# A change to a kernel

A Trainium2 kernel in raw Bass. Each change is traced through the code before it is run; then its result is given, and at the end why.

## The inputs

From the reference program:

~~~python
kernel_name = 'mk_vit_tower_d1_tok_img256_r4_a9f777'
~~~

The reference program's inputs, by name, type and shape:

~~~text
x: float32 [16, 1, 128, 512]
L0_tok_W: float32 [64, 64]
L0_tok_b: float32 [64]
L0_tok_pos_embed: float32 [1, 1024, 64]
L0_attn_kln_weight: float32 [8, 1, 8]
L0_attn_kln_bias: float32 [8, 1, 8]
L0_attn_vln_weight: float32 [8, 1, 8]
L0_attn_vln_bias: float32 [8, 1, 8]
L0_ffn_gate_w: float32 [64, 16]
L0_ffn_gate_b: float32 [16]
L0_ffn_w1: float32 [16, 64, 128]
L0_ffn_b1: float32 [16, 128]
L0_ffn_w2: float32 [16, 128, 64]
L0_ffn_b2: float32 [16, 64]
L0_ffn_gamma: float32 [64]
L0_ffn_beta: float32 [64]
~~~

## The kernel

This version passes the check below. Parts that the changes do not touch are left out, as marked.

~~~python
from contextlib import ExitStack
import concourse.bass as bass
from concourse import mybir
F32 = mybir.dt.float32
U32 = mybir.dt.uint32
ALU = mybir.AluOpType
ACT = mybir.ActivationFunctionType
AX_X = mybir.AxisListType.X
P = 128
B = 16
N = 1024
T = N // P
C = 64
# ... lines 14 to 17 left out
FH = 128
UN = P // NE
CHUNKS = FH // UN
W = 512
TILES = N // W
TT = W // P
STEP = CHUNKS * TILES
BANKS = 7
GRING = STEP
RRING = 4
EPS = 1e-5
TURN = 8
# ... lines 30 to 36 stand in the diff
    return g // TURN * len(POOL_SLOTS) + sum(x <= g % TURN for x in POOL_SLOTS)
def dve_gated(g):
    return g + 1 - pool_gated(g)
def has(batch):
    return 0 <= batch < B
def tower(nc, patches, tok_w, pos, vectors, kv_weight, kv_bias, per_row, w1, w2, b2, fixed, gates_turned,
          tokens_mem, x_mem, y_mem, embed_mem, out):
    with ExitStack() as ctx:
        def sb(name, shape, dt=F32):
            return ctx.enter_context(nc.sbuf_tensor(name, shape, dt))
        def sem(name):
            return ctx.enter_context(nc.semaphore(name))
        fixed_sb = sb("fixed_sb", [P, 2 * P + NE + T + 1])
        eye = fixed_sb[:, 0:P]
# ... lines 51 to 66 left out
        b1s = sb("b1s", [P, CHUNKS])
        w1f = sb("w1f", [P, CHUNKS * P])
        w2f = sb("w2f", [P, CHUNKS * C])
        nw2m = sb("nw2m", [P, CHUNKS])
        w2s = sb("w2s", [P, CHUNKS * C])
# ... lines 72 to 79 stand in the diff
        b2x = sb("b2x", [P, C])
        b2y = sb("b2y", [P, C])
        one8 = sb("one8", [P, T])
        epsc = sb("epsc", [P, 1])
        warm = sb("warm", [P, 1])
        xin = [sb(f"xin{i}", [P, W]) for i in range(2)]
# ... lines 86 to 98 left out
        den = sb("den", [P, GROUPS])
        rden = sb("rden", [P, GROUPS])
        naug = sb("naug", [P, T, C + 1])
        hcen = sb("hcen", [P, T * C])
        ht = sb("ht", [P, W])
        ht32 = sb("ht32", [P, T * C])
        e32 = sb("e32", [P, W])
        emb = sb("emb", [P, T * C])
        x32 = sb("x32", [P, T * C])
        y32 = sb("y32", [P, W])
        f = sb("f", [P, T * C])
# ... lines 110 to 112 left out
        am = sb("am", [P, 2 * C])
# ... lines 114 to 123 left out
        xs = [sb(f"xs{i}", [P, W]) for i in range(2)]
# ... lines 125 to 141 left out
        rl = [sb(f"rl{i}", [P, W]) for i in range(RRING)]
        hg = [sb(f"hg{i}", [P, W]) for i in range(GRING)]
        yt = sb("yt", [P, W])
# ... lines 145 to 159 left out
        ps = [ctx.enter_context(nc.psum_tensor(f"ps{i}", [P, W], F32)) for i in range(BANKS)]
        py = ctx.enter_context(nc.psum_tensor("py", [P, W], F32))
        pos_in, embed_in, ffn_in = sem("pos_in"), sem("embed_in"), sem("ffn_in")
# ... lines 163 to 170 stand in the diff
        embedded, h_ready, sums_ready, hmean_ready, mean1_ready = (
            sem(x) for x in ("embedded", "h_ready", "sums_ready", "hmean_ready", "mean1_ready"))
        sum1_ready, hc_ready, sq1_ready, hss_ready, sqt_ready, ss1_ready, std1_ready, hstd_ready = (
            sem(x) for x in ("sum1_ready", "hc_ready", "sq1_ready", "hss_ready", "sqt_ready",
                             "ss1_ready", "std1_ready", "hstd_ready"))
        rstd1_ready, den_ready, rden_ready, n_ready, hcen_ready = (
            sem(x) for x in ("rstd1_ready", "den_ready", "rden_ready", "n_ready", "hcen_ready"))
        ht_turned, ht_copied = sem("ht_turned"), sem("ht_copied")
        m_done, m_copied, t_done, t_copied, kv_done, am0_ready, am_ready = (
            sem(x) for x in ("m_done", "m_copied", "t_done", "t_copied", "kv_done", "am0_ready",
                             "am_ready"))
        attended, osc_ready, h2_ready, halves_ready, stats_ready = (
            sem(x) for x in ("attended", "osc_ready", "h2_ready", "halves_ready", "stats_ready"))
        std2_ready, nmean2_ready, rstd2_ready, shift2_ready, xn_ready, hb_ready = (
            sem(x) for x in ("std2_ready", "nmean2_ready", "rstd2_ready", "shift2_ready", "xn_ready",
                             "hb_ready"))
        x_turned, xs_ready = sem("x_turned"), sem("xs_ready")
        biased_ready = sem("biased_ready")
        logits_done, logit_ready, top_ready, topi_ready, topf_ready, gap_ready, egap_ready = (
            sem(x) for x in ("logits_done", "logit_ready", "top_ready", "topi_ready", "topf_ready",
                             "gap_ready", "egap_ready"))
        gden_ready, wt1_ready, wt2_ready, hits_ready, gats_ready, gates_ready = (
            sem(x) for x in ("gden_ready", "wt1_ready", "wt2_ready", "hits_ready", "gats_ready",
                             "gates_ready"))
        spread_ready = sem("spread_ready")
        g_turned, g_copied = sem("g_turned"), sem("g_copied")
        gates32_ready, gates_out, gates_in = (sem(x) for x in ("gates32_ready", "gates_out", "gates_in"))
        s_done, relu_done = sem("s_done"), sem("relu_done")
        gated_dve, gated_pool = sem("gated_dve"), sem("gated_pool")
        y_pairs = sem("y_pairs")
        x0_ready = sem("x0_ready")
        e32_ready, e_out, e_in = sem("e32_ready"), sem("e_out"), sem("e_in")
        ht32_ready, x32_ready, y32_ready = (sem(x) for x in ("ht32_ready", "x32_ready", "y32_ready"))
        ht_out, x_out, y_out, ht_in, x_in, f_in = (
            sem(x) for x in ("ht_out", "x_out", "y_out", "ht_in", "x_in", "f_in"))
        yc_ready, ss3_ready, std3_ready = (sem(x) for x in ("yc_ready", "ss3_ready", "std3_ready"))
        rstd3_ready, yn_ready, yg_ready, res_ready = (
            sem(x) for x in ("rstd3_ready", "yn_ready", "yg_ready", "res_ready"))
        y_half, end_copied, end_turned, end_y_ready, end_sq_ready, end_ss_ready = (
            sem(x) for x in ("y_half", "end_copied", "end_turned", "end_y_ready", "end_sq_ready", "end_ss_ready"))
        end_std_ready, end_rstd_ready, end_yg_ready, end_res_ready = (
            sem(x) for x in ("end_std_ready", "end_rstd_ready", "end_yg_ready", "end_res_ready"))
# ... lines 213 to 216 left out
        def wait(eng, s, value):
            if value > 0:
                eng.wait_ge(s, value)
# ... lines 220 to 244 left out
        def _(sp):
# ... lines 246 to 257 left out
            def gates_from_memory(k, par):
                sp.wait_ge(gates_out, 16 * k)
                wait(sp, y_pairs, CHUNKS * (k - 1))
# ... lines 261 to 272 left out
            def tokens_from_memory(k):
                sp.wait_ge(ht_out, P // 32 * 16 * (k - 2))
                sp.wait_ge(attended, k)
                sp.dma_start(ht[:, :], tokens_mem[:, :]).then_inc(ht_in, 16)
# ... lines 277 to 313 left out
            sp.dma_start(b1s[:, :], per_row[:, NE:NE + CHUNKS]).then_inc(b1_in, 16)
# ... lines 315 to 352 left out
        def _(pool):
# ... lines 354 to 360 left out
            def center_tokens(k):
# ... lines 362 to 367 left out
                nc.gpsimd.tensor_tensor(blocks(hcen), blocks(h[k % 3]), per_block(nmean1),
                                        ALU.add).then_inc(hcen_ready, 1)
            def add_attention(k):
# ... lines 371 to 373 left out
                nc.gpsimd.tensor_tensor(h2[:, :], osc[:, :], h[k % 3][:, :], ALU.add).then_inc(h2_ready, 1)
# ... lines 375 to 378 left out
            def gate_sum(k):
                pool.wait_ge(egap_ready, k + 1)
                wait(pool, wt1_ready, k)
                nc.gpsimd.tensor_tensor(gden[:, :], egap[:, :], one8[:, :], ALU.add).then_inc(gden_ready, 1)
            def experts(buf):
                return buf[:, :].rearrange("p (t e) -> p t e", e=NE)
            def weigh_experts(k):
                pool.wait_ge(wt1_ready, k + 1)
                pool.wait_ge(hits_ready, k + 1)
                if k == 1:
                    pool.wait_ge(spread_ready, 2)
# ... lines 390 to 398 left out
                if k > 0:
                    nc.gpsimd.tensor_tensor(gates[:, :], gat1[:, :], gat2[:, :], ALU.add).then_inc(gates_ready, 1)
# ... lines 401 to 406 left out
            def add_beta(k):
                pool.wait_ge(h2_ready, k + 1)
                wait(pool, res_ready, k - 3)
                nc.gpsimd.tensor_tensor(blocks(hb[k % 4]), blocks(h2), over_blocks(bet),
                                        ALU.add).then_inc(hb_ready, 1)
# ... lines 412 to 416 left out
            def add_residual(k):
                pool.wait_ge(yg_ready, k + 1)
                wait(pool, stored, 16 * k)
                nc.gpsimd.tensor_tensor(res[:, :], yg[:, :], hb[k % 4][:, :], ALU.add).then_inc(res_ready, 1)
            def gate_chunk(s, par, q):
                g = STEP * s + q
                n = pool_gated(g)
                pool.wait_ge(relu_done, n)
                wait(pool, y_pairs, (g - GRING) // 2 + 1)
                if s == 0:
                    pool.wait_ge(g_copied, 2)
                else:
                    pool.wait_ge(gates_in, UN * 16 * s)
                nc.gpsimd.tensor_tensor(pairs(hg[g % GRING]), pairs(rl[n % RRING]), gates_of(par, q % TILES),
                                        ALU.mult).then_inc(gated_pool, 1)
            def bias_products():
                pool.wait_ge(w2_in, 16)
                pool.wait_ge(b1_in, 16)
                nc.gpsimd.tensor_tensor(wb[:, :].rearrange("p (n c) -> p n c", c=C),
# ... lines 436 to 471 stand in the diff
                if s == 0:
                    add_beta(1)
                if has(s + 2):
                    add_attention(s + 2)
                if has(s + 1):
                    exp_gap(s + 1)
                    gate_sum(s + 1)
# ... lines 479 to 486 stand in the diff
                    times_gamma(s - 1)
                    add_residual(s - 1)
# ... lines 489 to 492 left out
        def _(act):
# ... lines 494 to 498 left out
            def square_heads(k):
                act.wait_ge(hc_ready, k + 1)
# ... lines 501 to 506 left out
            def roots(k):
                act.wait_ge(ss1_ready, k + 1)
                wait(act, rstd1_ready, k)
                wait(act, den_ready, k)
                nc.scalar.activation(std1[:, :], ss1[:, :], ACT.Sqrt, bias=epsc[:, 0:1],
                                     scale=1.0 / C).then_inc(std1_ready, 1)
                act.wait_ge(hss_ready, k + 1)
                nc.scalar.activation(hstd[:, :], hss[:, :], ACT.Sqrt,
                                     scale=1.0 / (HD - 1)).then_inc(hstd_ready, 1)
            def copy_ht(k):
                act.wait_ge(ht_turned, k + 1)
                wait(act, attended, k)
                nc.scalar.activation(ht[:, :], ps[1][:, :], ACT.Copy).then_inc(ht_copied, 1)
            def copy_m(k):
                act.wait_ge(m_done, k + 1)
                nc.scalar.activation(maug[:, :], ps[5][0:C + 1, 0:C + 1], ACT.Copy).then_inc(m_copied, 1)
            def copy_t(k):
                act.wait_ge(t_done, k + 1)
                nc.scalar.activation(tm[:, :], ps[5][0:C + 1, 0:C], ACT.Copy).then_inc(t_copied, 1)
            def root_again(k):
                act.wait_ge(stats_ready, k + 1)
                wait(act, rstd2_ready, k)
                wait(act, shift2_ready, k)
                nc.scalar.activation(std2[:, :], stats2[:, :, 1], ACT.Sqrt,
                                     bias=epsc[:, 0:1]).then_inc(std2_ready, 1)
                nc.scalar.activation(nmean2[:, :], stats2[:, :, 0], ACT.Copy,
                                     scale=-1.0).then_inc(nmean2_ready, 1)
# ... lines 534 to 541 left out
                    last = nc.scalar.activation(xn[k % 3][:, block_of(t)], h2[:, block_of(t)], ACT.Identity,
                                                bias=shift2[:, t:t + 1], scale=rstd2[:, t:t + 1])
                last.then_inc(xn_ready, 1)
# ... lines 545 to 550 stand in the diff
                nc.scalar.activation(gates_of(par, half), pairs(ps[3 + half]), ACT.Copy).then_inc(g_copied, 1)
            def add_gate_bias_rows(k):
                act.wait_ge(logits_done, k + 1)
                nc.scalar.activation(ps[4][:, P:2 * P], ps[4][:, 0:P], ACT.Identity,
# ... lines 555 to 566 left out
            def scale_last(k):
                act.wait_ge(rstd3_ready, k + 1)
                wait(act, yg_ready, k)
                for t in range(T):
                    last = nc.scalar.activation(yn[:, block_of(t)], yc[:, block_of(t)], ACT.Copy,
                                                scale=rstd3[:, t:t + 1])
                last.then_inc(yn_ready, 1)
            def relu(s, q):
                g = STEP * s + q
                n = pool_gated(g)
                c = q // TILES
                act.wait_ge(s_done, g + 1)
                wait(act, gated_pool, n - RRING)
                nc.scalar.activation(rl[n % RRING][:, :], ps[bank_of(g)][:, :], ACT.Relu,
                                     bias=b1s[:, c:c + 1]).then_inc(relu_done, 1)
            def negate_b1():
                act.wait_ge(b1_in, 16)
                nc.scalar.activation(nb1[:, :], b1s[:, :], ACT.Copy, scale=-1.0).then_inc(nb1_ready, 1)
            def out_weight_means(first, last_c):
                if first == 0:
                    act.wait_ge(w2_in, 16)
                for c in range(first, last_c):
                    last = nc.scalar.activation(w2s[:, block_of(c)], w2f[:, block_of(c)], ACT.Copy, scale=-1.0 / C,
# ... lines 590 to 596 stand in the diff
                last.then_inc(centred, 1)
            square_heads(0)
            square_tokens(0)
            roots(0)
            copy_ht(0)
            negate_b1()
            out_weight_means(0, CHUNKS // 2)
            copy_m(0)
# ... lines 605 to 632 stand in the diff
                                root_again(1)
                            if pool_gated(q) == NORMALISE_AFTER:
                                normalise_again(1)
                if s == 0:
                    copy_x(1, 1, bank=1)
# ... lines 638 to 646 left out
                if has(s + 2):
                    root_again(s + 2)
                if has(s + 3):
                    roots(s + 3)
                if has(s + 2):
                    normalise_again(s + 2)
                if has(s + 3):
                    copy_m(s + 3)
                if has(s + 3):
                    copy_t(s + 3)
            pipeline(step)
            for half in range(2):
                act.wait_ge(y_half, half + 1)
                nc.scalar.activation(yt[:, half_of(half)], (py, ps[2])[half][:, 0:W // 2],
                                     ACT.Copy).then_inc(end_copied, 1)
# ... lines 662 to 668 left out
        def _(dve):
            dve.wait_ge(pos_in, 2 * 16)
            nc.vector.tensor_tensor(blocks(posb), blocks(posb), over_blocks(tokb),
                                    ALU.add).then_inc(pos_ready, 1)
# ... lines 673 to 680 left out
            def add_position(k, bank=6):
                dve.wait_ge(embedded, k + 1)
                wait(dve, h2_ready, k - 2)
                nc.vector.tensor_tensor(h[k % 3][:, :], ps[bank][:, :], posb[:, :], ALU.add).then_inc(h_ready, 1)
            def add_position_from_memory(k):
                dve.wait_ge(e_in, 16 * (k - 3))
                wait(dve, h2_ready, k - 2)
                nc.vector.tensor_tensor(h[k % 3][:, :], emb[:, :], posb[:, :], ALU.add).then_inc(h_ready, 1)
            def head_sums(k):
                dve.wait_ge(h_ready, k + 1)
                nc.vector.tensor_reduce(hsum[:, :], heads(h[k % 3]), AX_X, ALU.add).then_inc(sums_ready, 1)
            def token_sums(k):
                dve.wait_ge(sums_ready, k + 1)
                nc.vector.tensor_reduce(sum1[:, :], hsum[:, :].rearrange("p (t g) -> p t g", g=HEADS),
                                        AX_X, ALU.add).then_inc(sum1_ready, 1)
# ... lines 696 to 702 left out
            def center_heads(k):
                dve.wait_ge(hmean_ready, k + 1)
                nc.vector.tensor_tensor(heads(hc[k % 2]), heads(h[k % 3]), per_head(hmean),
                                        ALU.subtract).then_inc(hc_ready, 1)
            def head_squares(k):
                dve.wait_ge(sq1_ready, k + 1)
                wait(dve, hstd_ready, k)
                nc.vector.tensor_reduce(hss[:, :], heads(sq1), AX_X, ALU.add).then_inc(hss_ready, 1)
            def token_squares(k):
                dve.wait_ge(sqt_ready, k + 1)
                wait(dve, std1_ready, k)
                nc.vector.tensor_reduce(ss1[:, :], blocks(sqt), AX_X, ALU.add).then_inc(ss1_ready, 1)
            def groups(buf):
                return buf[:, :].rearrange("p (t g) -> p t g", g=HEADS)
            def token_scale(k, par):
                dve.wait_ge(std1_ready, k + 1)
                nc.vector.reciprocal(rstd1[par][:, :], std1[:, :]).then_inc(rstd1_ready, 1)
            def head_denominators(k):
                dve.wait_ge(std1_ready, k + 1)
                dve.wait_ge(hstd_ready, k + 1)
                nc.vector.scalar_tensor_tensor(groups(den), per_block(std1, HEADS), EPS, groups(hstd),
                                               ALU.mult, ALU.add).then_inc(den_ready, 1)
            def invert_heads(k):
                dve.wait_ge(den_ready, k + 1)
                nc.vector.reciprocal(rden[:, :], den[:, :]).then_inc(rden_ready, 1)
            def normalise_heads(k):
                dve.wait_ge(rden_ready, k + 1)
                wait(dve, m_done, k)
                nc.vector.tensor_tensor(
                    naug[:, :, 0:C].rearrange("p t (g d) -> p t g d", d=HD),
                    hc[k % 2][:, :].rearrange("p (t g d) -> p t g d", g=HEADS, d=HD),
                    rden[:, :].rearrange("p (t g) -> p t g", g=HEADS).unsqueeze(3)
                    .to_broadcast([P, T, HEADS, HD]), ALU.mult).then_inc(n_ready, 1)
            def attention_matrix(k):
                dve.wait_ge(kv_done, k + 1)
                nc.vector.tensor_tensor(am0[:, :].rearrange("p (n c) -> p n c", n=2),
                                        ps[5][:, 0:C].unsqueeze(1).to_broadcast([P, 2, C]),
                                        mask_n[:, :].rearrange("p (n c) -> p n c", n=2),
                                        ALU.mult).then_inc(am0_ready, 1)
            def add_identity(k):
                dve.wait_ge(am0_ready, k + 1)
                wait(dve, attended, k)
                nc.vector.tensor_tensor(am[:, :], am0[:, :], eye[:, :], ALU.add).then_inc(am_ready, 1)
            def scale_attention(k, par):
                dve.wait_ge(attended, k + 1)
# ... lines 748 to 767 left out
            def normalise_half_of_first():
# ... lines 769 to 772 left out
                last.then_inc(x0_ready, 1)
            def experts(buf):
                return buf[:, :].rearrange("p (t e) -> p t e", e=NE)
            def add_gate_bias(k):
                dve.wait_ge(logits_done, k + 1)
                nc.vector.tensor_tensor(experts(logit), ps[4][:, 0:T * NE].rearrange("p (t e) -> p t e", e=NE),
                                        over_blocks(gbias, NE), ALU.add).then_inc(logit_ready, 1)
            def turn_logits_32(k):
                dve.wait_ge(biased_ready, k)
                nc.vector.transpose(logit[:, :], ps[4][:, P:2 * P]).then_inc(logit_ready, 1)
# ... lines 783 to 817 left out
            def spread_gates(half):
# ... lines 819 to 822 left out
                nc.vector.tensor_tensor(spread[:, half * W:(half + 1) * W].rearrange("p (j u e) -> p j u e", u=UN, e=NE),
                                        each_unit(gat1), each_unit(gat2), ALU.add).then_inc(spread_ready, 1)
# ... lines 825 to 832 left out
            def turn_embedding_32(k):
                dve.wait_ge(embedded, k + 1)
                wait(dve, e_out, 8 * 16 * (k - 4))
                for n, bank in enumerate((6, 3)):
                    last = nc.vector.transpose(e32[:, n * W // 2:(n + 1) * W // 2], ps[bank][:, 0:W // 2])
                last.then_inc(e32_ready, 1)
            def turn_y_32(k):
                dve.wait_ge(y_pairs, CHUNKS * (k + 1))
                wait(dve, y_out, P // 32 * 16 * k)
                nc.vector.transpose(y32[:, :], py[:, :]).then_inc(y32_ready, 1)
# ... lines 843 to 846 left out
            def gate_chunk(s, par, q):
                g = STEP * s + q
                c = q // TILES
                dve.wait_ge(s_done, g + 1)
                wait(dve, y_pairs, (g - GRING) // 2 + 1)
                if s == 0:
                    dve.wait_ge(g_copied, q % TILES + 1)
                else:
                    dve.wait_ge(gates_in, UN * 16 * s)
                if s == 0 and q == 0:
                    dve.wait_ge(nb1_ready, 1)
                nc.vector.scalar_tensor_tensor(pairs(hg[g % GRING]), pairs(ps[bank_of(g)]), nb1[:, c:c + 1],
                                               gates_of(par, q % TILES), ALU.max, ALU.mult).then_inc(gated_dve, 1)
            def by_chunk(buf):
# ... lines 861 to 866 stand in the diff
                dve.wait_ge(bias_added, 2)
                nc.vector.tensor_reduce(b2m[:, :], b2c[:, :].rearrange("p (n c) -> p n c", c=C), AX_X,
                                        ALU.add).then_inc(bias_means, 1)
                dve.wait_ge(bias_means, 1)
                for n, row in enumerate((b2x, b2y)):
                    nc.vector.scalar_tensor_tensor(row[:, :], b2m[:, n:n + 1].to_broadcast([P, C]), -1.0 / C,
                                                   b2c[:, n * C:(n + 1) * C], ALU.mult,
                                                   ALU.add).then_inc(out_weights, 1)
            def add_ffn(k):
                dve.wait_ge(f_in, 16 * (k + 1))
                if k == 0:
                    dve.wait_ge(x0_ready, 1)
                dve.wait_ge(xn_ready, k + 1)
                wait(dve, yn_ready, k)
                nc.vector.tensor_tensor(yc[:, :], f[:, :], xn[k % 3][:, :], ALU.add).then_inc(yc_ready, 1)
# ... lines 882 to 885 left out
            add_position(0)
# ... lines 887 to 889 left out
            center_heads(0)
            add_position(1, bank=4)
            head_squares(0)
            token_squares(0)
            head_sums(1)
            token_scale(0, 0)
            head_denominators(0)
            invert_heads(0)
            normalise_heads(0)
            token_sums(1)
            token_mean(1)
            center_heads(1)
            add_position(2, bank=2)
            head_sums(2)
            attention_matrix(0)
            add_identity(0)
            token_sums(2)
            token_mean(2)
            head_squares(1)
            token_squares(1)
            scale_attention(0, 0)
# ... lines 911 to 944 stand in the diff
                    for q in range(STEP):
                        if not on_pool(q):
                            gate_chunk(s, par, q)
                        if q == 0 and s > 0 and has(s + 2):
# ... lines 949 to 958 stand in the diff
                    turn_logits_32(s + 1)
                if has(s + 2):
                    scale_attention(s + 2, par)
# ... lines 962 to 964 left out
                    top_places(s + 1)
                    places_as_floats(s + 1)
                if has(s - 1):
# ... lines 968 to 973 stand in the diff
                        add_position_from_memory(s + 3)
                    head_sums(s + 3)
                    token_sums(s + 3)
# ... lines 977 to 981 left out
                if has(s + 3):
                    center_heads(s + 3)
# ... lines 984 to 987 left out
                if has(s + 3):
                    head_squares(s + 3)
# ... lines 990 to 997 stand in the diff
                    invert_heads(s + 3)
                    normalise_heads(s + 3)
# ... lines 1000 to 1007 left out
            for half in range(2):
# ... lines 1009 to 1011 left out
                nc.vector.tensor_tensor(end_y[:, half_of(half)], ps[1 + 2 * half][:, 0:W // 2],
                                        xn[(B - 1) % 3][:, half_of(half)], ALU.add).then_inc(end_y_ready, 1)
                dve.wait_ge(end_sq_ready, half + 1)
                nc.vector.tensor_reduce(end_ss[:, few], end_sq[:, half_of(half)].rearrange("p (t c) -> p t c", c=C),
                                        AX_X, ALU.add).then_inc(end_ss_ready, 1)
# ... lines 1017 to 1025 left out
                nc.vector.tensor_tensor(end_res[:, half_of(half)], end_yg[:, half_of(half)],
                                        hb[(B - 1) % 4][:, half_of(half)], ALU.add).then_inc(end_res_ready, 1)
        @block.tensor
        def _(pe):
            pe.wait_ge(wt_in, 16)
            def slot_read(g):
                if on_pool(g):
                    pe.wait_ge(relu_done, pool_gated(g))
                else:
                    pe.wait_ge(gated_dve, dve_gated(g))
# ... lines 1036 to 1038 left out
            def embed_patches(k, par, bank=6):
                pe.wait_ge(loaded, 16 * (k + 1))
                if bank == 6:
                    wait(pe, osc_ready, k - 1)
                    wait(pe, h_ready, k)
                if k == 3:
                    pe.wait_ge(h_ready, 3)
                for j in range(TT):
                    last = nc.tensor.matmul(ps[bank][:, j * P:(j + 1) * P], xin[par][:, j * P:(j + 1) * P],
                                            wt[:, :], start=True, stop=True)
                last.then_inc(embedded, 1)
            def keep_busy(n):
                for _ in range(n):
                    nc.tensor.matmul(ps[0][:, 0:P], wt[:, :], wt[:, :], start=True, stop=True)
            def embed_channels(k, par):
                pe.wait_ge(loaded, 16 * (k + 1))
                pe.wait_ge(osc_ready, k - 1)
                for g in range(2):
                    for n, bank in enumerate((6, 3)):
                        rows = slice(n * C, (n + 1) * C)
                        last = nc.tensor.matmul(ps[bank][g * C:(g + 1) * C, 0:W // 2], wt[rows, rows],
# ... lines 1060 to 1062 left out
            def turn_tokens(k):
# ... lines 1064 to 1066 left out
                wait(pe, ht_copied, k)
                for j in range(TT):
                    last = nc.tensor.transpose(ps[1][:, j * P:(j + 1) * P], hcen[:, j * P:(j + 1) * P], eye[:, :])
                last.then_inc(ht_turned, 1)
            def gram(k):
                if k == 0:
                    pe.wait_ge(ones_ready, 2)
                pe.wait_ge(n_ready, k + 1)
                wait(pe, am0_ready, k)
                for t in range(T):
                    last = nc.tensor.matmul(ps[5][0:C + 1, 0:C + 1], naug[:, t, :], naug[:, t, :],
                                            start=(t == 0), stop=(t == T - 1))
                last.then_inc(m_done, 1)
            def times_v(k):
                if k == 0:
                    pe.wait_ge(kv_weights, 2)
                pe.wait_ge(m_copied, k + 1)
                nc.tensor.matmul(ps[5][0:C + 1, 0:C], maug[:, :], vaug[:, :], start=True,
                                 stop=True).then_inc(t_done, 1)
            def times_k(k):
                pe.wait_ge(t_copied, k + 1)
                nc.tensor.matmul(ps[5][:, 0:C], kaug[:, :], tm[:, :], start=True,
                                 stop=True).then_inc(kv_done, 1)
            def attention(k):
                pe.wait_ge(am_ready, k + 1)
                if k < 3:
                    pe.wait_ge(ht_copied, k + 1)
                else:
                    pe.wait_ge(ht_in, 16 * (k - 2))
                bank_after_slot(k - 2, 27)
                if k < 3:
                    pe.wait_ge(h_ready, k + 2)
                wait(pe, osc_ready, k)
                for j in range(TT):
                    last = nc.tensor.matmul(ps[6][:, j * P:(j + 1) * P], ht[:, j * P:(j + 1) * P], am[:, :],
                                            start=True, stop=True)
                last.then_inc(attended, 1)
            def x_in_place(k):
                if k < 2:
                    pe.wait_ge(xs_ready, k + 1)
                else:
                    pe.wait_ge(x_in, 16 * (k - 1))
            def turn_x(k, bank=4):
                pe.wait_ge(xn_ready, k + 1)
                if k == 0:
                    pe.wait_ge(x0_ready, 1)
                    pe.wait_ge(h_ready, 2)
                else:
                    bank_after_slot(k - 1, 29)
                for j in range(TT):
                    last = nc.tensor.transpose(ps[bank][:, j * P:(j + 1) * P], xn[k % 3][:, j * P:(j + 1) * P], eye[:, :])
                last.then_inc(x_turned, 1)
            def gate_logits(k, par):
                if k == 0:
                    pe.wait_ge(ffn_in, 3 * 16)
                x_in_place(k)
                bank_after_slot(k - 1, 25)
                if k == 0:
                    for j in range(TT):
                        last = nc.tensor.matmul(ps[4][:, 2 * j * NE:2 * (j + 1) * NE], xs[par][:, j * P:(j + 1) * P],
                                                gw2[:, :], start=True, stop=True)
                else:
                    for j in range(TT):
                        last = nc.tensor.matmul(ps[4][2 * j * NE:2 * (j + 1) * NE, 0:P], gw2[:, :],
                                                xs[par][:, j * P:(j + 1) * P], start=True, stop=True,
                                                skip_group_check=True)
                last.then_inc(logits_done, 1)
            def turn_gates(half):
                pe.wait_ge(spread_ready, half + 1)
                pe.wait_ge(logit_ready, 1)
                for j in range(TT):
                    b = TT * half + j
# ... lines 1139 to 1144 stand in the diff
                if n == 1 and s == 1:
                    pe.wait_ge(xs_ready, 2)
                if n == 2 and s == 0:
# ... lines 1148 to 1160 left out
            def hidden(s, par, q):
# ... lines 1162 to 1172 left out
                nc.tensor.matmul(ps[bank_of(g)][:, :], w1f[rows, c * P:(c + 1) * P], xs[par][rows, :],
                                 start=True, stop=True).then_inc(s_done, 1)
            def combine(s, par, c):
                g = STEP * s + TILES * c
                pe.wait_ge(gated_dve, dve_gated(g + 1))
                pe.wait_ge(gated_pool, pool_gated(g + 1))
# ... lines 1179 to 1185 stand in the diff
                                            skip_group_check=True)
                if c == CHUNKS - 2:
                    if s == 0:
                        pe.wait_ge(out_weights, 2)
                    for tile in range(TILES):
                        last = nc.tensor.matmul(py[tile * C:(tile + 1) * C, :], (b2x, b2y)[tile][:, :],
# ... lines 1192 to 1194 left out
            def combine_half(par, c, half):
                g = STEP * (B - 1) + TILES * c
                y = (py, ps[2])[half]
                pe.wait_ge(gated_dve, dve_gated(g + 1))
# ... lines 1199 to 1201 left out
                for tile in range(TILES):
                    last = nc.tensor.matmul(y[tile * C:(tile + 1) * C, 0:W // 2], w2s[:, c * C:(c + 1) * C],
                                            hg[(g + tile) % GRING][:, half_of(half)], start=c == 0,
                                            stop=c == CHUNKS - 1, skip_group_check=True)
                if c == CHUNKS - 2:
                    for tile in range(TILES):
                        nc.tensor.matmul(y[tile * C:(tile + 1) * C, 0:W // 2], (b2x, b2y)[tile][:, :],
                                         gates_of(par, tile, half * TT // 2, (half + 1) * TT // 2),
                                         start=False, stop=False, skip_group_check=True)
                if c == CHUNKS - 1:
                    last.then_inc(y_half, 1)
            def turn_half(half):
                pe.wait_ge(end_copied, half + 1)
                for j in range(TT // 2):
                    i = half * TT // 2 + j
                    last = nc.tensor.transpose(ps[1 + 2 * half][:, j * P:(j + 1) * P], yt[:, i * P:(i + 1) * P],
                                               eye[:, :])
                last.then_inc(end_turned, 1)
            keep_busy(6)
            embed_patches(0, 0)
            embed_patches(1, 1, bank=4)
            keep_busy(6)
            turn_tokens(0)
            embed_patches(2, 0, bank=2)
            keep_busy(4)
            gram(0)
            keep_busy(2)
            times_v(0)
            times_k(0)
# ... lines 1231 to 1253 stand in the diff
                        hidden(s, par, q)
                        if q == FIRST_SLOTS - 1 and s > 0 and has(s + 2):
                            times_k(s + 2)
                if s == 0:
                    turn_x(1, bank=1)
                    attention(2)
                    gate_logits(1, 1)
                else:
                    if has(s + 1):
                        gate_logits(s + 1, 1 - par)
                    if has(s + 2):
                        attention(s + 2)
                if has(s) and has(s + 1):
                    for c in range(CHUNKS):
                        combine(s, par, c)
                if has(s + 3):
                    gram(s + 3)
                if has(s + 4):
                    embed_channels(s + 4, par)
                if has(s + 3):
                    times_v(s + 3)
            pipeline(step)
            par = (B - 1) % 2
            for c in range(CHUNKS):
                combine_half(par, c, 0)
            for c in range(CHUNKS):
# ... lines 1280 to 1283 left out
def kernel(x, L0_tok_W, L0_tok_b, L0_tok_pos_embed, L0_attn_kln_weight, L0_attn_kln_bias,
# ... lines 1285 to 1290 left out
    w1 = np.asarray(L0_ffn_w1).reshape(NE, C, CHUNKS, UN).transpose(1, 2, 3, 0).reshape(C, CHUNKS * P)
# ... lines 1292 to 1332 left out
~~~

## The check

Each version is built for the chip and then run in the instruction-level simulator with its race detector on. The run must end, and the outputs must be finite and agree with the reference within bounds. A version can fail by a data race, a semaphore race, a deadlock, NaN or inf, wrong values, a read of memory that it has not written, or a refusal by the build. The simulator fills memory that was never written with NaN and refuses most reads of bytes that still belong to an earlier tile.

## Change 1, to the kernel above

~~~diff
--- before.py
+++ after.py
@@ -30,7 +30,7 @@
 AHEAD = 3
 FIRST_SLOTS = 2
 POOL_SLOTS = (1, 3, 5)
-STATISTICS_AFTER, ROOT_AFTER, SCALE_AFTER, SHIFT_AFTER, NORMALISE_AFTER = 3, 3, 7, 4, 6
+MATRIX_AFTER, STATISTICS_AFTER, ROOT_AFTER, SCALE_AFTER, SHIFT_AFTER, NORMALISE_AFTER = 2, 4, 3, 7, 4, 6
 def on_pool(g):
     return g % TURN in POOL_SLOTS
 def pool_gated(g):
@@ -72,8 +72,8 @@
         nb1 = sb("nb1", [P, CHUNKS])
         wb = sb("wb", [P, CHUNKS * C])
         wbs = sb("wbs", [P, C])
-        wbh = sb("wbh", [P, 2 * C])
-        wbt = wb[:, 3 * C:4 * C]
+        wbm = sb("wbm", [P, 4 * C])
+        wbt = wbm[:, 3 * C:4 * C]
         b2f = sb("b2f", [P, C])
         b2m = sb("b2m", [P, 2])
         b2c = sb("b2c", [P, 2 * C])
@@ -163,8 +163,8 @@
         wt_in, b1_in, w2_in, b2_in = sem("wt_in"), sem("b1_in"), sem("w2_in"), sem("b2_in")
         pos_ready, kv_weights, ones_ready, zero_ready = (
             sem(x) for x in ("pos_ready", "kv_weights", "ones_ready", "zero_ready"))
-        nb1_ready, nmeans_ready, centred, products_ready, products_folded, bias_summed, out_weights = (
-            sem(x) for x in ("nb1_ready", "nmeans_ready", "centred", "products_ready", "products_folded",
+        nb1_ready, nmeans_ready, centred, products_ready, folded, fold_copied, bias_summed, out_weights = (
+            sem(x) for x in ("nb1_ready", "nmeans_ready", "centred", "products_ready", "folded", "fold_copied",
                              "bias_summed", "out_weights"))
         bias_added, bias_means = sem("bias_added"), sem("bias_means")
         loaded, stored, one8_ready = sem("loaded"), sem("stored"), sem("one8_ready")
@@ -436,36 +436,23 @@
                                         w2f[:, :].rearrange("p (n c) -> p n c", c=C),
                                         b1s[:, :].unsqueeze(2).to_broadcast([P, CHUNKS, C]),
                                         ALU.mult).then_inc(products_ready, 1)
-            def bias_sums():
-                pool.wait_ge(products_ready, 1)
-                nc.gpsimd.tensor_tensor(wb[:, 0:8 * C], wb[:, 0:8 * C], wb[:, 8 * C:16 * C],
-                                        ALU.add).then_inc(products_folded, 1)
-                pool.wait_ge(products_folded, 1)
-                nc.gpsimd.tensor_tensor(wb[:, 0:4 * C], wb[:, 0:4 * C], wb[:, 4 * C:8 * C],
-                                        ALU.add).then_inc(products_folded, 1)
-                pool.wait_ge(products_folded, 2)
-                nc.gpsimd.tensor_tensor(wbh[:, :], wb[:, 0:2 * C], wb[:, 2 * C:4 * C],
-                                        ALU.add).then_inc(products_folded, 1)
-                pool.wait_ge(products_folded, 3)
-                nc.gpsimd.tensor_tensor(wbs[:, :], wbh[:, 0:C], wbh[:, C:2 * C], ALU.add).then_inc(bias_summed, 1)
             center_tokens(0)
             center_tokens(1)
             center_tokens(2)
             add_attention(0)
-            pool.wait_ge(hc_ready, 3)
             add_beta(0)
             shift_again(0)
-            pool.wait_ge(x0_ready, 1)
+            pool.wait_ge(n_ready, 2)
             bias_products()
             exp_gap(0)
             gate_sum(0)
             weigh_experts(0)
-            pool.wait_ge(spread_ready, 2)
+            gate_chunk(0, 0, POOL_SLOTS[0])
             add_attention(1)
             def step(s, par):
                 if has(s):
                     for q in range(STEP):
-                        if on_pool(q):
+                        if on_pool(q) and (s > 0 or q > POOL_SLOTS[0]):
                             gate_chunk(s, par, q)
                         if s == 0 and pool_gated(q) == SHIFT_AFTER and on_pool(q):
                             shift_again(1)
@@ -479,8 +466,6 @@
                     weigh_experts(s + 1)
                 if has(s + 3):
                     center_tokens(s + 3)
-                if s == 0:
-                    bias_sums()
                 if has(s + 2):
                     add_beta(s + 2)
                 if has(s - 1):
@@ -545,6 +530,9 @@
             def copy_x(k, par, bank=4):
                 act.wait_ge(x_turned, k + 1)
                 nc.scalar.activation(xs[par][:, :], ps[bank][:, :], ACT.Copy).then_inc(xs_ready, 1)
+            def copy_fold():
+                act.wait_ge(folded, 1)
+                nc.scalar.activation(wbm[:, :], py[:, 0:4 * C], ACT.Copy).then_inc(fold_copied, 1)
             def copy_gates(k, par, half):
                 act.wait_ge(g_turned, 2 * k + half + 1)
                 wait(act, y_pairs, CHUNKS * (k - 1))
@@ -590,7 +578,7 @@
                                                 accum_out=nw2m[:, c:c + 1])
                 last.then_inc(nmeans_ready, 1)
             def centre_out_weights(first, last_c):
-                act.wait_ge(nmeans_ready, 2)
+                act.wait_ge(nmeans_ready, 3)
                 for c in range(first, last_c):
                     last = nc.scalar.activation(w2s[:, block_of(c)], w2f[:, block_of(c)], ACT.Identity,
                                                 bias=nw2m[:, c:c + 1])
@@ -605,28 +593,31 @@
             copy_t(0)
             square_heads(1)
             square_tokens(1)
-            out_weight_means(CHUNKS // 2, CHUNKS)
+            out_weight_means(CHUNKS // 2, CHUNKS - 2)
             roots(1)
             copy_ht(1)
             square_tokens(2)
+            out_weight_means(CHUNKS - 2, CHUNKS)
+            root_again(0)
             square_heads(2)
-            root_again(0)
             normalise_again(0)
+            copy_x(0, 0)
+            roots(2)
+            centre_out_weights(0, CHUNKS // 2)
             copy_m(1)
-            roots(2)
-            copy_x(0, 0)
             copy_t(1)
-            centre_out_weights(0, CHUNKS // 2)
-            copy_m(2)
-            copy_t(2)
-            copy_ht(2)
             centre_out_weights(CHUNKS // 2, CHUNKS)
             copy_gates(0, 0, 0)
             copy_gates(0, 0, 1)
+            relu(0, POOL_SLOTS[0])
+            copy_ht(2)
+            copy_m(2)
+            copy_t(2)
+            copy_fold()
             def step(s, par):
                 if has(s):
                     for q in range(STEP):
-                        if on_pool(q):
+                        if on_pool(q) and (s > 0 or q > POOL_SLOTS[0]):
                             relu(s, q)
                         if s == 0 and on_pool(q):
                             if pool_gated(q) == ROOT_AFTER:
@@ -861,6 +852,9 @@
                 return buf[:, :].rearrange("p (n c) -> p n c", c=C)
             def out_bias():
                 dve.wait_ge(b2_in, 16)
+                dve.wait_ge(fold_copied, 1)
+                nc.vector.tensor_reduce(wbs[:, :], wbm[:, :].rearrange("p (m c) -> p c m", c=C), AX_X,
+                                        ALU.add).then_inc(bias_summed, 1)
                 dve.wait_ge(bias_summed, 1)
                 nc.vector.tensor_tensor(b2c[:, 0:C], wbs[:, :], b2f[:, :], ALU.add).then_inc(bias_added, 1)
                 nc.vector.tensor_tensor(b2c[:, C:2 * C], wbt, b2f[:, :], ALU.add).then_inc(bias_added, 1)
@@ -911,34 +905,32 @@
             token_scale(1, 1)
             head_denominators(1)
             invert_heads(1)
-            center_heads(2)
             statistics(0, 0)
             statistics(0, 1)
             aggregate(0)
-            normalise_heads(1)
+            center_heads(2)
             scale_again(0)
             normalise_half_of_first()
+            normalise_heads(1)
+            token_squares(2)
             head_squares(2)
-            token_squares(2)
-            add_position(3, bank=2)
-            token_scale(2, 0)
-            head_denominators(2)
-            invert_heads(2)
-            normalise_heads(2)
             add_gate_bias(0)
             top_values(0)
             top_gap(0)
-            attention_matrix(1)
-            add_identity(1)
+            add_position(3, bank=2)
             top_places(0)
             places_as_floats(0)
             mark_experts(0)
             first_weight(0)
             weigh_first_experts()
-            attention_matrix(2)
-            add_identity(2)
+            attention_matrix(1)
+            add_identity(1)
             spread_gates(0)
             spread_gates(1)
+            token_scale(2, 0)
+            head_denominators(2)
+            invert_heads(2)
+            normalise_heads(2)
             scale_attention(1, 1)
             def step(s, par):
                 if has(s):
@@ -949,10 +941,13 @@
                             attention_matrix(s + 2)
                             add_identity(s + 2)
                         if s == 0 and not on_pool(q):
+                            if dve_gated(q) == MATRIX_AFTER:
+                                attention_matrix(2)
                             if dve_gated(q) == STATISTICS_AFTER:
                                 statistics(1, 0)
                                 statistics(1, 1)
                                 aggregate(1)
+                                add_identity(2)
                             if dve_gated(q) == SCALE_AFTER:
                                 scale_again(1)
                 if has(s + 1):
@@ -968,6 +963,8 @@
                     add_ffn(s - 1)
                 if has(s + 1):
                     mark_experts(s + 1)
+                    if s == 0:
+                        out_bias()
                     first_weight(s + 1)
                 if has(s + 3):
                     if s > 0:
@@ -990,8 +987,6 @@
                     token_squares(s + 3)
                 if has(s + 2):
                     scale_again(s + 2)
-                if s == 0:
-                    out_bias()
                 if has(s + 3):
                     token_scale(s + 3, 1 - par)
                     head_denominators(s + 3)
@@ -1139,6 +1134,12 @@
                     last = nc.tensor.transpose(ps[3 + half][:, j * P:(j + 1) * P],
                                                spread[:, b * P:(b + 1) * P], eye[:, :])
                 last.then_inc(g_turned, 1)
+            def fold_products():
+                pe.wait_ge(products_ready, 1)
+                for r in range(4):
+                    last = nc.tensor.matmul(py[:, 0:4 * C], eye[:, :], wb[:, 4 * C * r:4 * C * (r + 1)],
+                                            start=r == 0, stop=r == 3)
+                last.then_inc(folded, 1)
             def small_read(s, n):
                 if n == 1 and s == 0:
                     pe.wait_ge(ht_copied, 3)
@@ -1179,7 +1180,8 @@
                 if c == 0:
                     wait(pe, y32_ready, s)
                     if s == 0:
-                        pe.wait_ge(centred, 1)
+                        pe.wait_ge(centred, 2)
+                        pe.wait_ge(fold_copied, 1)
                 for tile in range(TILES):
                     last = nc.tensor.matmul(py[tile * C:(tile + 1) * C, :], w2s[:, c * C:(c + 1) * C],
                                             hg[(g + tile) % GRING][:, :], start=c == 0, stop=c == CHUNKS - 1,
@@ -1231,23 +1233,25 @@
             turn_tokens(1)
             attention(0)
             keep_busy(20)
+            embed_patches(3, 1, bank=2)
+            keep_busy(10)
+            turn_x(0)
+            keep_busy(5)
+            gate_logits(0, 0)
+            fold_products()
             gram(1)
-            embed_patches(3, 1, bank=2)
-            turn_x(0)
             times_v(1)
-            keep_busy(3)
-            gate_logits(0, 0)
+            keep_busy(2)
             times_k(1)
             turn_tokens(2)
-            keep_busy(2)
-            gram(2)
-            times_v(2)
-            attention(1)
-            times_k(2)
             for q in range(AHEAD):
                 hidden(0, 0, q)
             turn_gates(0)
             turn_gates(1)
+            attention(1)
+            gram(2)
+            times_v(2)
+            times_k(2)
             def step(s, par):
                 if has(s):
                     for q in range(AHEAD if s == 0 else 0, STEP):
~~~

### Trace

1. The hunks in the diff's order.
 - Constants: MATRIX_AFTER=2 is new, and STATISTICS_AFTER goes from 3 to 4.
 - Buffers: `wbh` [P,2C] becomes `wbm` [P,4C], and `wbt` is now a view of `wbm`.
 - Semaphores: `products_folded` goes; `folded` and `fold_copied` come.
 - Pool: `bias_sums` goes. The waits on `hc_ready` 3, `x0_ready` 1 and `spread_ready` 2 go, a wait on `n_ready` 2 comes, and `gate_chunk(0,0,1)` moves to the prologue.
 - ACT: `copy_fold` (py to wbm) is new. `out_weight_means` is split in three and `nmeans_ready` is awaited at 3. The prologue is reordered, with `relu(0,1)` ahead of `copy_ht(2)`.
 - DVE: `out_bias` reduces `wbm` and runs earlier. `attention_matrix(2)` and `add_identity(2)` go into step 0. The prologue is reordered.
 - PE: `fold_products` into py is new, and `combine` waits for `centred` 2 and `fold_copied` 1. The prologue is reordered: hidden 0..2 and turn_gates now come before attention(1), gram(2), times_v(2) and times_k(2).

2. Fold values. The old code uses `wb[:, 8 * C:16 * C]`, so CHUNKS=16, UN=8, NE=16, STEP=32. The four matmuls add columns 256r..256r+255 through `eye`, so `wbm` column block m holds the sum of chunks with c mod 4 = m. The old fold left chunks 3, 7, 11 and 15 in `wb[:, 3C:4C]`, and the new `wbt` holds the same. The reduce over "p c m" sums all 16 chunks into `wbs`, as before. The values agree.

3. Fold legality and order. The output is 256 fp32 columns, inside one bank, with start at r=0 and stop at r=3. The PE waits for `products_ready` 1, ACT for `folded` 1, and DVE for `fold_copied` 1 before reading `wbm`. `combine` at c=0 waits for `fold_copied` 1 before it overwrites py. ACT may read PSUM. This part is sound.

4. Weights. `out_weight_means` runs for 0..7, 8..13 and 14..15, so `nmeans_ready` reaches 3, and both centring calls wait for 3. Two centring calls give `centred` 2, which `combine` awaits. The counts match.

5. Could `fold_products` block early? It needs `bias_products`, which waits for `n_ready` 2, given by DVE `normalise_heads(1)`. Ahead of that DVE instruction stand `scale_again(0)` and `normalise_half_of_first`, which depend on `root_again(0)` and on Pool's `shift_again(0)`. Both stand before any need for the fold. `root_again(0)` follows ACT `copy_ht(1)`, which waits for `attended` 1, and attention(0) precedes the fold on the PE. It closes.

6. Slot counts. `dve_gated(2)` = 3-1 = 2, so `attention_matrix(2)` follows q=2. `pool_gated(1)` = 1, so the early Pool `gate_chunk(0,0,1)` waits for `relu_done` 1 and `g_copied` 2. Both step loops skip q=1 at s=0, so nothing is issued twice.

7. Which bank does slot 1 use? The body of `bank_of` is left out. The printed uses fix a pattern: attention writes ps[6] after `bank_after_slot(k - 2, 27)`, gate_logits writes ps[4] after slot 25, and `turn_x(1, bank=1)` follows slot 29. With 7 banks, 27 mod 7 = 6, 25 mod 7 = 4 and 29 mod 7 = 1. The slot numbers are the same for every k, so the mapping restarts each step. Slot q uses bank q mod 7, and slots 0, 1, 2 use ps[0], ps[1], ps[2]. That agrees with AHEAD=3 ending before ps[3] and ps[4], where `turn_gates` writes.

8. Is ps[1] free when hidden(0,0,1) runs? Just before it, `turn_tokens(2)` writes all of ps[1], and only ACT's `copy_ht(2)` reads it. `small_read` has `if n == 1 and s == 0: pe.wait_ge(ht_copied, 3)`, the guard for this reuse. Its neighbour `n == 1 and s == 1` waits for `xs_ready` 2, the copy of `turn_x(1, bank=1)`, so n=1 names bank 1 (slot 1 gives the same). The call sits in the omitted lines of `hidden`, but this is the first hidden write into that bank.

9. When does `ht_copied` reach 3? `copy_ht(2)` is the third increment. New ACT order: `copy_gates(0,0,0)`, `copy_gates(0,0,1)`, `relu(0,1)`, `copy_ht(2)`.
 - `copy_gates(0,0,0)` waits for `g_turned` 1. The PE issues `turn_gates(0)` only after `hidden(0,0,1)` and `hidden(0,0,2)`.
 - `relu(0,1)` waits for `s_done` 2, which is the increment of `hidden(0,0,1)` itself.
 - `copy_ht(2)` also has `wait(act, attended, k)` with k=2. attention(1), the second increment, now stands behind the hiddens and both turn_gates on the PE.
 The PE at slot 1 waits for `ht_copied` 3, and ACT can produce it only after work queued behind that same PE wait. The cycle is closed three times over.

10. Did the old order avoid it? There attention(1) preceded hidden(0,0,0), and ACT ran `copy_ht(2)` before both copy_gates calls and before any relu. `ht_copied` 3 therefore needed nothing at or after slot 1, and the move is what closes the cycle.

11. Could another engine break it? `ht_copied` is incremented only in `copy_ht`. ACT is strict FIFO by the Trainium skill's TensorE page, and its instructions wait in order. The same page lets the PE pull only weight loads ahead, never attention(1)'s matmuls past waiting ones. If the guard were not called, `hidden(0,0,1)` would overwrite ps[1] before `copy_ht(2)` read it; the printed wait makes that the lesser case.

12. Remaining places. `gram(2)` after hidden uses ps[5], guarded by `am0_ready` 2 from `attention_matrix(1)` in the DVE prologue. `add_identity(2)` waits for `attended` 2, which PE gives before step 0. `wbm` adds 512 bytes per partition, a small growth. `out_bias` stands before anything on DVE that depends on combine(0). No separate fault appears here.

13. Weighing. The fold path is sound in values and order. The first thing met is the PE's wait in slot 1 of step 0 for `ht_copied` 3, while ACT stands at `copy_gates(0,0,0)` for a `g_turned` that comes later on the PE. That stall holds on every schedule. An overwrite of ps[1] is the alternative only if the omitted lines never apply the guard. The forecast is a deadlock.

Verdict before the run: it deadlocks (chance of passing: 7 in 100).

### Result

The version deadlocked.

~~~text
DeadlockException: Deadlock detected!
simulate(): machine quiescent with 16 timeline(s) still parked — deadlock:
  Core 0: ACT waits for PE, PE waits for ACT.
  Core 0: ACT is stuck at I-2300 (Activation, kernel.py:539): g_turned (Sem179) is 0 and must be >= 1. PE I-6945 (Matmult, kernel.py:1134) would add 1, but comes 6 instructions after I-6937, where PE is stuck; 1 more instruction would add to it.
  Core 0: PE is stuck at I-6937 (Matmult, kernel.py:1174): ht_copied (Sem143) is 2 and must be >= 3. ACT I-2307 (Activation, kernel.py:504) would add 1, but comes 4 instructions after I-2300, where ACT is stuck.
  Core 0: PL is stuck at I-918 (EventSemaphore, just before kernel.py:430): relu_done (Sem185) is 0 and must be >= 1. ACT I-2304 (Activation, kernel.py:568) would add 1, but comes 2 instructions after I-2300, where ACT is stuck; 191 more instructions would add to it.
  Core 0: SP is stuck at I-74 (DMACopy, kernel.py:257): gates32_ready (Sem181) is 0 and must be >= 1. DVE I-4010 (StreamTranspose, kernel.py:837) wou
~~~

## Trying a fix

Step 9 found it. The PE is stuck in `hidden` at `ht_copied` 2 of 3, and ACT at `g_turned` 0 of 1. `copy_ht(2)` must precede both `copy_gates` calls. Since it waits for `attended` 2, `attention(1)` must also precede the hidden loop.

~~~diff
--- before.py
+++ after.py
@@ -608,8 +608,8 @@
             copy_t(1)
             centre_out_weights(CHUNKS // 2, CHUNKS)
+            copy_ht(2)
             copy_gates(0, 0, 0)
             copy_gates(0, 0, 1)
             relu(0, POOL_SLOTS[0])
-            copy_ht(2)
             copy_m(2)
             copy_t(2)
@@ -1245,9 +1245,9 @@
             times_k(1)
             turn_tokens(2)
+            attention(1)
             for q in range(AHEAD):
                 hidden(0, 0, q)
             turn_gates(0)
             turn_gates(1)
-            attention(1)
             gram(2)
             times_v(2)
~~~

`attention(1)` needs `am_ready` 2, which rests on `times_k(1)`, `copy_t(1)` and `add_identity(1)`, all ahead of the gate transposes. It then gives `attended` 2, `copy_ht(2)` gives `ht_copied` 3, and slot 1 can start. No count or buffer changes, and the fold, the early slot and the later `gram(2)` stay. The remaining risk is a hidden second fault, such as a bank guard in left-out lines or a race from the removed Pool waits; a pass is likelier. Chance of passing: 84 in 100.

The patched version passed the check.

The run confirms that the stall is gone and the outputs agree; the patched version was not run on a chip. The patch cures the fault. The cause's "must also precede the hidden loop" is too strong: by the printed waits only slot 1 needs `attention(1)` ahead of it, and slot 2 comes behind slot 1 in the loop. Slot 0 could stay ahead, if it writes `ps[0]` as step 7 infers; its own waits are in left-out lines. The patch takes back two moves of the change, `attention(1)` behind the hiddens and `copy_ht(2)` behind the gate copies; no run tested either move alone.

## Why change 1 failed

The rule comes from the code and the message: a wait cannot be met by work queued behind it, on the waiting engine or behind another engine's wait that needs it. The skill page has ACT strictly FIFO and matmuls in program order, so a chip would hang too (not run). In the passing kernel, the second attention and the third token copy both stood ahead of the work that reuses the bank, which protected these lines.

The trace in hindsight. The forecast was right, and by the true cause. Step 9 decided it, with step 8 supplying the bank 1 guard. Step 9's "closed three times over" is a miscount: four ACT waits close the cycle, namely `g_turned` 1, `g_turned` 2, `s_done` 2 and `attended` 2. Step 6's `dve_gated(2)` = 2 and step 4's `nmeans_ready` 3 recount correctly.

Steps 7 and 8 inferred the body of `bank_of` and the call of `small_read` from left-out lines. The message settles that a `hidden` matmul waits for `ht_copied` 3, so the overwrite named in step 11 as a lesser case does not arise. Step 12's claim about `out_bias` and combine(0) also rests on left-out lines; the patched version keeps that order and passes in the simulator.

To carry over. When prologue work is reordered on two in-order engines, trace each bank-reuse wait back to the copy that meets it, and check that every wait ahead of and inside that copy is met by work issued before the reusing instruction. Moving the copy is not enough if its own buffer-reuse wait still points behind that instruction.
